# A change to a kernel

A Trainium2 kernel in Tile for eight cores. Each change is traced through the code before it is run; then its result is given, and at the end why.

## The inputs

From the reference program:

~~~python
kernel_name = 'mk_seq_postln_d1_jaxref_r8_c85992'
~~~

The reference program's inputs, by name, type and shape, before any split over the cores:

~~~text
L0_attn_h: bfloat16 [4, 1024, 128]
L0_attn_ln_w: bfloat16 [2, 128]
L0_attn_ln_b: bfloat16 [2, 128]
L0_attn_Wk: bfloat16 [2, 128, 128]
L0_attn_Wv: bfloat16 [2, 128, 128]
L0_attn_Wr: bfloat16 [2, 128, 128]
L0_attn_Wo: bfloat16 [2, 128, 128]
L0_ffn_router_w: bfloat16 [128, 8]
L0_ffn_router_b: bfloat16 [8]
L0_ffn_w_c_fc: bfloat16 [8, 128, 512]
L0_ffn_b_c_fc: bfloat16 [8, 1, 512]
L0_ffn_w_gate: bfloat16 [8, 128, 512]
L0_ffn_b_gate: bfloat16 [8, 1, 512]
L0_ffn_w_c_proj: bfloat16 [8, 512, 128]
L0_ffn_b_c_proj: bfloat16 [8, 1, 128]
~~~

## The kernel

This version passes the check below.

~~~python
import numpy as np
import concourse.bass as bass
import concourse.tile as tile
from concourse import mybir
from concourse.replica_groups import get_cc_xor_peer_info
F32 = mybir.dt.float32
F16 = mybir.dt.float16
BF16 = mybir.dt.bfloat16
ALU = mybir.AluOpType
ACTF = mybir.ActivationFunctionType
AX = mybir.AxisListType
ENG = mybir.EngineType
NE = 4
CAP = 307
CP = 308
SP_ = 384
D = 128
CH = 256
NCH = 2
NT = 8
def input_shard_spec():
    batch = ("core_a", "core_b")
    return {
        "L0_attn_h": (batch, "hbm", None),
        "L0_ffn_w_c_fc": ("hbm", None, None),
        "L0_ffn_b_c_fc": ("hbm", None, None),
        "L0_ffn_w_gate": ("hbm", None, None),
        "L0_ffn_b_gate": ("hbm", None, None),
        "L0_ffn_w_c_proj": ("hbm", None, None),
        "L0_ffn_b_c_proj": ("hbm", None, None),
    }
class Env:
    pass
class Ordered:
    def __init__(self, tc, eng):
        self.tc, self.eng = tc, eng
    def __getattr__(self, name):
        f = getattr(self.eng, name)
        return lambda *a, **k: self.tc.keep_in_program_order(f(*a, **k))
def kernel(tc, ins, outs):
    nc = tc.nc
    g = Env()
    g.out = outs[0]
    with (
        tc.sbuf_pool(name="const", bufs=1) as cp,
        tc.sbuf_pool(name="work", bufs=3) as wp,
        tc.tile_pool(name="dram", bufs=1, space=bass.MemoryType.DRAM) as dp,
    ):
        g.cp, g.wp, g.dp = cp, wp, dp
        _load(tc, nc, ins, g)
        with tc.collective(replica_groups=[list(range(8))], shared_outs=g.shared, sems=8) as cc:
            with tc.psum_pool(name="ps1", bufs=1) as pp:
                _mix(tc, nc, cc, g, pp)
            with tc.psum_pool(name="ps2", bufs=1, reuse_waits="tile") as pp:
                _moe(tc, nc, cc, g, pp)
def _load(tc, nc, ins, g):
    cp = g.cp
    nc.scalar.preload_act_table_set("natural_log_exp_and_others")
    hb = g.hb = cp.tile([128, NCH, 2, D], BF16, name="hb")
    hsrc = ins["L0_attn_h"][0].rearrange("(c p j) d -> p c j d", c=NCH, p=128)
    nc.sync.dma_start(out=hb[:, 0], in_=hsrc[:, 0])
    nc.scalar.dma_start(out=hb[:, 1], in_=hsrc[:, 1])
    w_raw = g.w_raw = cp.tile([128, 4, 2, D], BF16, name="w_raw")
    def wload(eng, k, nm):
        eng.dma_start(out=w_raw[:, k], in_=ins[nm].rearrange("l e d -> e l d"))
    fvec = g.fvec = cp.tile([32, D], BF16, name="fvec")
    lnw = g.lnw = cp.tile([128, 2, D], BF16, name="lnw")
    lnb = g.lnb = cp.tile([128, 2, D], BF16, name="lnb")
    idx = g.idx = cp.tile([128, 2 * CH], F32, name="idx")
    nc.gpsimd.memset(lnb[:], 0.0)
    one2 = g.one2 = cp.tile([128, 128], BF16, name="one2")
    nc.gpsimd.memset(one2[:], 1.0)
    nc.gpsimd.iota(idx[:], pattern=[[1, 2 * CH]], base=1, channel_multiplier=0, allow_small_or_imprecise_dtypes=True)
    nc.sync.dma_start(out=lnw[:].rearrange("p l d -> p (l d)"), in_=ins["L0_attn_ln_w"][:, :].flatten().partition_broadcast(128))
    wload(nc.scalar, 1, "L0_attn_Wv")
    wload(nc.sync, 0, "L0_attn_Wk")
    wload(nc.scalar, 2, "L0_attn_Wr")
    nc.sync.dma_start(out=lnb[0:1].rearrange("p l d -> p (l d)"), in_=ins["L0_attn_ln_b"][:, :].flatten().unsqueeze(0))
    wload(nc.sync, 3, "L0_attn_Wo")
    nc.sync.dma_start(out=fvec[0:16], in_=ins["L0_ffn_b_c_fc"].rearrange("e o (t p) -> (e o t) p", p=128))
    nc.sync.dma_start(out=fvec[16:32], in_=ins["L0_ffn_b_gate"].rearrange("e o (t p) -> (e o t) p", p=128))
    rw = cp.tile([128, 8], BF16, name="rw")
    rb = g.rb = cp.tile([128, 8], BF16, name="rb")
    nc.sync.dma_start(out=rw[:], in_=ins["L0_ffn_router_w"][:, :])
    nc.sync.dma_start(out=rb[:], in_=ins["L0_ffn_router_b"][:].partition_broadcast(128))
    pid_s = nc.sync.partition_id()
    h4 = (pid_s % 2) * 4
    g.hs = (1 - pid_s % 2, pid_s % 2)
    rwl = g.rwl = cp.tile([128, 2, NE], BF16, name="rwl")
    rbl = g.rbl = cp.tile([128, 2, NE], BF16, name="rbl")
    wfc = g.wfc = cp.tile([128, NE, 512], BF16, name="wfc")
    wga = g.wga = cp.tile([128, NE, 512], BF16, name="wga")
    wpr = g.wpr = cp.tile([128, NE, 4, D], BF16, name="wpr")
    nc.sync.dma_start(out=wga[:], in_=ins["L0_ffn_w_gate"].rearrange("e c h -> c e h"))
    nc.sync.dma_start(out=wfc[:], in_=ins["L0_ffn_w_c_fc"].rearrange("e c h -> c e h"))
    for k, o4 in enumerate((h4, 4 - h4)):
        nc.sync.dma_start(out=rwl[:, k], in_=ins["L0_ffn_router_w"][:, bass.ds(o4, 4)])
        nc.sync.dma_start(out=rbl[:, k], in_=ins["L0_ffn_router_b"][bass.ds(o4, 4)].partition_broadcast(128))
    bpr = g.bpr = cp.tile([128, D], BF16, name="bpr")
    gT = g.gT = cp.tile([128, 2, 512], BF16, name="gT")
    pin = g.pin = tc.keep_in_program_order
    g.carry = [cp.tile([128, 1], F32, name="carry%d" % l) for l in range(2)]
    for l in range(2):
        nc.gpsimd.memset(g.carry[l][:], 0.0)
    identf = g.identf = cp.tile([128, 128], F32, name="identf")
    nc.gpsimd.memset(identf[:], 0.0)
    nc.gpsimd.affine_select(out=identf[:], in_=identf[:], compare_op=ALU.not_equal, fill=1.0, base=0,
                            pattern=[[-1, 128]], channel_multiplier=1)
    identb = g.identb = cp.tile([128, 128], BF16, name="identb")
    nc.gpsimd.memset(identb[:], 0.0)
    nc.gpsimd.affine_select(out=identb[:], in_=identb[:], compare_op=ALU.not_equal, fill=1.0, base=0,
                            pattern=[[-1, 128]], channel_multiplier=1)
    zf = g.zf = cp.tile([128, 512], BF16, name="zf")
    g.zf_ins = g.pin(nc.vector.memset(zf[:], 0.0))
    eps = g.eps = cp.tile([128, 1], F32, name="eps")
    pin(nc.vector.memset(eps[:], 1e-5))
    decay = g.decay = cp.tile([128, CH], F32, name="decay")
    for k in range(2):
        pin(nc.vector.memset(decay[:, k * D:(k + 1) * D], 0.95))
    g.hv4 = (nc.vector.partition_id() % 2) * 4
    identh = g.identh = cp.tile([128, 128], F16, name="identh")
    nc.gpsimd.tensor_copy(identh[:], identf[:])
    nc.gpsimd.memset(bpr[:], 0.0)
    lows = g.lows = cp.tile([128, 128], BF16, name="lows")
    nc.gpsimd.memset(lows[:], 0.0)
    g.lgp = cp.tile([128, NT, 8], F32, name="lgp")
    g.x1a = cp.tile([128, NT, D], BF16, name="x1a")
    g.recv1 = [cp.tile([128, 2 * D], BF16, name="recv1_%d" % c) for c in range(2)]
    g.recv2 = [cp.tile([128, 8, 2 * D], BF16, name="recv2_%d" % c) for c in range(2)]
    g.shared = [g.carry[0][:], g.carry[1][:], g.lgp[:], g.x1a[:], g.recv1[0][:], g.recv1[1][:], g.recv2[0][:], g.recv2[1][:]]
    g.wpr_load = lambda: nc.sync.dma_start(out=wpr[:], in_=ins["L0_ffn_w_c_proj"].rearrange("e (t p) c -> p e t c", p=128))
    nc.sync.dma_start(out=bpr[4:8], in_=ins["L0_ffn_b_c_proj"].rearrange("e o c -> (e o) c"))
    g.rw = rw
def _late_consts(tc, nc, g):
    cp, lows = g.cp, g.lows
    P = Ordered(tc, nc.gpsimd)
    P.affine_select(out=lows[:], in_=lows[:], compare_op=ALU.is_gt, fill=-1.0, base=0, pattern=[[1, 128]],
                    channel_multiplier=-1)
    iot = g.iot = cp.tile([128, CP], F16, name="iot")
    P.iota(iot[:], pattern=[[1, CP]], base=0, channel_multiplier=0, allow_small_or_imprecise_dtypes=True)
    sidx = g.sidx = cp.tile([128, 5], F32, name="sidx")
    P.iota(sidx[:, 0:3], pattern=[[128, 3]], base=0, channel_multiplier=1, allow_small_or_imprecise_dtypes=True)
    P.iota(sidx[:, 3:5], pattern=[[128, 2]], base=64, channel_multiplier=1, allow_small_or_imprecise_dtypes=True)
    P.iota(sidx[64:128, 2:3], pattern=[[0, 1]], base=0, channel_multiplier=1, allow_small_or_imprecise_dtypes=True)
    P.affine_select(out=sidx[0:64, 2:3], in_=sidx[0:64, 2:3], compare_op=ALU.is_gt, fill=-7.0, base=CAP - 256,
                    pattern=[[0, 1]], channel_multiplier=-1)
    P.affine_select(out=sidx[:, 4:5], in_=sidx[:, 4:5], compare_op=ALU.is_gt, fill=-7.0, base=CAP - 192,
                    pattern=[[0, 1]], channel_multiplier=-1)
    rmask = g.rmask = cp.tile([128, NE, 2 * NT], BF16, name="rmask")
    P.memset(rmask[:], 1.0)
    P.memset(rmask[:, :, 0:1], 0.0)
    g.a = []
    for e in range(NE):
        a = cp.tile([128, 4, SP_], BF16, name="a%d" % e)
        if e % 2:
            P.memset(a[:, :, 0:64], 0.0)
            P.memset(a[:, :, 64 + CAP:SP_], 0.0)
        else:
            P.memset(a[:, :, CAP:SP_], 0.0)
        g.a.append(a)
def _gate_consts(tc, nc, g):
    cp, P = g.cp, Ordered(tc, nc.gpsimd)
    low = -1e30
    msk = cp.tile([128, 2, 2, 5, 8], F32, name="msk")
    P.memset(msk[:, 0], low)
    P.memset(msk[:, 1], 0.0)
    for v, x in ((0, 0.0), (1, low)):
        for pr in range(2):
            P.memset(msk[:, v, pr, 0:2, 2 * pr:2 * pr + 1], x)
            P.memset(msk[:, v, pr, 3:5, 2 * pr + 1:2 * pr + 2], x)
            P.memset(msk[0:64, v, pr, 2, 2 * pr:2 * pr + 1], x)
            P.memset(msk[64:128, v, pr, 2, 2 * pr + 1:2 * pr + 2], x)
    gc = g.gc = cp.tile([128, 2, 2, 5, 8], F32, name="gc")
    rb = g.rbl[:].rearrange("p k e -> p (k e)").unsqueeze(1).to_broadcast([128, 20, 8])
    P.tensor_tensor(gc[:].rearrange("p v q t e -> p (v q t) e"), msk[:].rearrange("p v q t e -> p (v q t) e"), rb, ALU.add)
def _slot_consts(tc, nc, g):
    cp, P = g.cp, Ordered(tc, nc.gpsimd)
    P.memset(g.gT[:], 0.0)
    xd = g.xd = cp.tile([128, NE, SP_], BF16, name="xd")
    for e in range(NE):
        if e % 2:
            P.memset(xd[:, e, 0:64], 0.0)
            P.memset(xd[:, e, 64 + CAP:SP_], 0.0)
        else:
            P.memset(xd[:, e, CAP:SP_], 0.0)
class _Stats:
    def __init__(self, tc, nc, wp, g, n):
        self.tc, self.nc, self.g = tc, nc, g
        self.st = wp.tile([128, n, 6], F32, name="st")
        self.mv = wp.tile([128, n, 2], F32, name="mv")
        self.ve = wp.tile([128, n], F32, name="ve")
        self.rs = wp.tile([128, n], F32, name="rs")
        self.pin = tc.keep_in_program_order
    def bn(self, i, src):
        return self.pin(self.nc.vector.bn_stats(self.st[:, i], src))
    def aggr(self, i, n=1):
        for k in range(i, i + n):
            x = self.pin(self.nc.vector.bn_aggr(self.mv[:, k], self.st[:, k]))
        return x
    def root(self, i, n):
        act = self.nc.scalar.activation
        self.pin(act(self.ve[:, i:i + n], self.mv[:, i:i + n, 1], ACTF.Ln, bias=self.g.eps[:, 0:1]))
        return self.pin(act(self.rs[:, i:i + n], self.ve[:, i:i + n], ACTF.Exp, scale=-0.5))
    def root_act(self, i, n):
        return self.pin(self.nc.scalar.activation(self.ve[:, i:i + n], self.mv[:, i:i + n, 1], ACTF.Sqrt, bias=self.g.eps[:, 0:1]))
    def recip(self, i, n):
        self.pin(self.nc.vector.reciprocal(self.rs[:, i:i + n], self.ve[:, i:i + n]))
def _neg_mean(nc, wp, pin, mv, rs):
    n = rs.shape[1]
    nm = wp.tile([128, n], F32, name="nm")
    pin(nc.vector.scalar_tensor_tensor(nm[:], mv[:, :, 0], -1.0, rs[:], ALU.mult, ALU.mult))
    return nm
def _mix(tc, nc, cc, g, pp):
    cp, wp = g.cp, g.wp
    hb, identf, identb, decay = g.hb, g.identf, g.identb, g.decay
    def psT(name, shape=(128, 512), dt=F32):
        return pp.tile(list(shape), dt, name=name, tag="T", bufs=3)
    def psK(name, shape=(128, 512), dt=F32):
        return pp.tile(list(shape), dt, name=name, tag="K", bufs=2)
    def psW(name, shape=(128, 512), dt=F32):
        return pp.tile(list(shape), dt, name=name, tag="W", bufs=2)
    pin = g.pin
    F = pp.tile([128, 512], F32, name="F", tag="F", bufs=1)
    dk = cp.tile([128, 2 * CH], F32, name="dk")
    pin(nc.scalar.activation(dk[:], g.idx[:], ACTF.Copy, scale=-float(np.log(0.95))))
    def fill(after, n):
        for _ in range(n):
            m = nc.tensor.matmul(F[:], lhsT=g.zf[:, 0:128], rhs=g.zf[:], start=True, stop=True)
            tc.add_manual_dep(m.ins, after.ins.name, mybir.DependencyInfo(mybir.DependencyClass.Sync,
                                                                         mybir.DependencyReason.DATA), reason="fill")
            pin(m)
    g.fill = fill
    fill(g.zf_ins, 7)
    x1f = g.x1f = cp.tile([128, 4, D], F32, name="x1f")
    W = [psW("W%d" % c) for c in range(NCH)]
    Wx = [w[:, 0:272].rearrange("p (j d) -> p j d", j=2) for w in W]
    Wv, zv = [w[:, :, 0:D] for w in Wx], [w[:, :, D:136] for w in Wx]
    V, A, mm, tr = nc.vector, nc.scalar, nc.tensor.matmul, nc.tensor.transpose
    wT = cp.tile([128, 3, 2, D], BF16, name="wT")
    woT = cp.tile([128, 2, 136], F32, name="woT")
    wo32 = cp.tile([128, 2, D], F32, name="wo32")
    neg = cp.tile([128, 128], BF16, name="neg")
    rwc = cp.tile([128, 8], F32, name="rwc")
    rw2 = cp.tile([128, 2, 8], F16, name="rw2")
    hT = cp.tile([128, 4, D], BF16, name="hT")
    pin(A.activation(neg[:], g.one2[:], ACTF.Copy, scale=-1.0 / D))
    pw = psT("pw", (128, 1024), BF16)
    pwv = pw[:, 0:768].rearrange("p (k l d) -> p k l d", k=3, l=2)
    def wtr(ks):
        for k in ks:
            for l in range(2):
                pin(tr(pwv[:, k, l], g.w_raw[:, k, l], identb[:]))
    wtr((1, 0))
    def normed(l):
        src = [hb[:, c] if l == 0 else Wv[c] for c in range(NCH)]
        t = _Stats(tc, nc, wp, g, 4)
        xc = wp.tile([128, NCH, 2, D], F32, name="xc")
        xn = wp.tile([128, NCH, 2, D], F32, name="xn")
        pt = [psT("pt"), psT("pt")]
        def center(i):
            c, j = divmod(i, 2)
            pin(V.scalar_tensor_tensor(xc[:, c, j], src[c][:, j], t.mv[:, i, 0:1], g.lnw[:, l], ALU.subtract, ALU.mult))
        def scaled(i):
            c, j = divmod(i, 2)
            if i < 2:
                pin(A.activation(xn[:, c, j], xc[:, c, j], ACTF.Copy, scale=t.rs[:, i:i + 1]))
            else:
                pin(V.tensor_scalar(xn[:, c, j], xc[:, c, j], t.rs[:, i:i + 1], None, ALU.mult))
        t.bn(0, src[0][:, 0])
        k = t.bn(1, src[0][:, 1])
        if l:
            fill(k, 3)
        t.aggr(0, 2)
        t.root(0, 2)
        t.bn(2, src[1][:, 0])
        center(0)
        k = t.bn(3, src[1][:, 1])
        if l:
            fill(k, 2)
        center(1)
        t.aggr(2, 2)
        scaled(0)
        scaled(1)
        t.root(2, 2)
        center(2)
        center(3)
        scaled(2)
        scaled(3)
        if l == 0:
            _late_consts(tc, nc, g)
        else:
            _gate_consts(tc, nc, g)
        for c in range(NCH):
            ptv = pt[c][:, 0:CH].rearrange("d (p j) -> d j p", j=2)
            for j in range(2):
                pin(tr(ptv[:, j], xn[:, c, j], identf[:]))
                pin(mm(ptv[:, j], lhsT=g.lnb[:, l], rhs=g.one2[:], start=False, stop=True, skip_group_check=True))
            if l == 0 and c == 0:
                wtr((2,))
                pin(V.tensor_copy(wT[:, :, 0], pwv[:, :, 0]))
        return pt
    def kvr(l, pt):
        hi = [wp.tile([128, CH], F16, name="hi") for c in range(NCH)]
        lo = [wp.tile([128, CH], F16, name="lo") for c in range(NCH)]
        pk = [psK("pk") for c in range(NCH)]
        for c in range(NCH):
            pin(A.activation(hi[c][:], pt[c][:, 0:CH], ACTF.Copy))
            pin(V.tensor_tensor(lo[c][:], pt[c][:, 0:CH], hi[c][:], ALU.subtract))
        dst = [[pk[c][:, 0:CH], pk[c][:, CH:2 * CH], pt[c][:, CH:2 * CH]] for c in range(NCH)]
        def part(c, k, x, first, last):
            pin(mm(dst[c][k], lhsT=wT[:, k, l], rhs=x[c][:], start=first, stop=last, skip_group_check=True))
        for c in range(NCH):
            for k in (1, 0):
                part(c, k, hi, k == 1, False)
            if c:
                part(0, 2, hi, True, False)
                part(0, 2, lo, False, True)
            for k in (1, 0):
                part(c, k, lo, False, True)
        part(1, 2, hi, True, False)
        part(1, 2, lo, False, True)
        return dst
    def gates(l, kvs, rp):
        ex = [wp.tile([128, CH], F32, name="ex") for c in range(NCH)]
        lg = [wp.tile([128, CH], F32, name="lg") for c in range(NCH)]
        th = [wp.tile([128, CH], F32, name="th") for c in range(NCH)]
        ld = [wp.tile([128, CH], F32, name="ld") for c in range(NCH)]
        q = [wp.tile([128, CH], F32, name="q", bufs=4) for c in range(NCH)]
        def ex_(c):
            pin(A.activation(ex[c][:], kvs[c][2], ACTF.Exp, scale=-1.0))
        def lg_(c):
            pin(A.activation(lg[c][:], ex[c][:], ACTF.Ln, bias=1.0))
            g.q = pin(nc.gpsimd.tensor_tensor(ld[c][:], lg[c][:], dk[:, c * CH:(c + 1) * CH], ALU.add))
        def th_(c):
            g.th = pin(A.activation(th[c][:], lg[c][:], ACTF.Exp, scale=-1.0))
        def q_(c):
            g.th = pin(A.activation(q[c][:], ld[c][:], ACTF.Exp, scale=-1.0))
        vs = [evac(kvs[0][1])]
        ex_(0)
        vs.append(evac(kvs[1][1]))
        if l == 0:
            pin(A.activation(rwc[:], rp, ACTF.Copy))
            pin(A.activation(rw2[:, 0], rp, ACTF.Copy, scale=2.0))
            for k in range(2):
                pin(mm(wr[:, k], lhsT=wo32[:, k], rhs=rwc[:], start=True, stop=True))
        lg_(0)
        ex_(1)
        lg_(1)
        th_(0)
        th_(1)
        if l == 0:
            pin(A.activation(woT[:, :, D:136], wr, ACTF.Copy))
        q_(0)
        q_(1)
        return vs, list(zip(th, q))
    def evac(v):
        vs = wp.tile([128, CH], F32, name="vs")
        g.last = pin(A.activation(vs[:], v, ACTF.Copy))
        return vs
    def prod(k, v, vs):
        kv = wp.tile([128, CH], F32, name="kv")
        g.last = pin(V.tensor_tensor(kv[:], k, vs[:], ALU.mult))
        return kv
    def scan(kv, S_prev):
        S = wp.tile([128, CH], F32, name="S", bufs=4)
        init = 0.0 if S_prev is None else S_prev[:, CH - 1:CH]
        g.last = pin(V.tensor_tensor_scan(S[:], decay[:, 0:CH], kv[:], init, ALU.mult, ALU.add))
        return S
    def gated(th, S):
        y0 = wp.tile([128, CH], F32, name="y0", bufs=4)
        g.last = pin(V.tensor_tensor(y0[:], th[:], S[:], ALU.mult))
        return y0
    def back(l, c, y0, q):
        y = wp.tile([128, CH], F32, name="y")
        g.y = pin(V.scalar_tensor_tensor(y[:], q[:], g.carry[l][:], y0[:], ALU.mult, ALU.add))
        yv = y[:].rearrange("e (p j) -> e j p", j=2)
        for j in range(2):
            pin(mm(Wx[c][:, j], lhsT=yv[:, j], rhs=woT[:, l], start=False, stop=True, skip_group_check=True))
    def carry(l, S):
        for arm in tc.SwitchCoreId([ENG.Pool]):
            r = arm.logical % 8
            peer = get_cc_xor_peer_info(arm.logical, 1, node_id_4=arm.node_id_4)
            if r % 2 == 0:
                cc.remote_dma(g.carry[l][:], S[:, CH - 1:CH], remote_sem=cc.sems[l], pid=peer.peer_pid,
                              routing_id=peer.peer_routing_id, dma_engine_mask=peer.peer_dma_mask)
            else:
                cc.wait_inc(cc.sems[l], bin(peer.peer_dma_mask).count("1"), acquire=[g.carry[l][:]])
    wr = W[1][:, 304:320].rearrange("p (l e) -> p l e", l=2)
    for l in range(2):
        pt = normed(l)
        S, yq = [None] * NCH, [None] * NCH
        kvs = kvr(l, pt)
        if l == 0:
            for k in range(2):
                pin(tr(pw[:, 768 + k * 128:896 + k * 128], g.w_raw[:, 3, k], identb[:]))
        if l == 0:
            rp = W[1][:, 288:296]
            pin(A.activation(wo32[:], g.w_raw[:, 3], ACTF.Copy, scale=0.05))
            pin(mm(rp, lhsT=identb[:], rhs=g.rw[:], start=True, stop=False))
            pin(mm(rp, lhsT=neg[:], rhs=g.rw[:], start=False, stop=True))
        vs, gt = gates(l, kvs, rp)
        if l == 0:
            ph = psK("ph", (128, 1024), BF16)
            for i in range(4):
                pin(tr(ph[:, i * 128:(i + 1) * 128], hb[:, i // 2, i % 2], identb[:]))
            pin(A.activation(woT[:, :, 0:D], pw[:, 768:1024].rearrange("p (l d) -> p l d", l=2), ACTF.Copy, scale=0.05))
        fill(g.last, 2)
        if l == 0:
            for c in range(NCH):
                pin(mm(Wv[c], lhsT=identb[:], rhs=hb[:, c], start=True, stop=False, skip_group_check=True))
        for c in range(NCH):
            S[c] = scan(prod(kvs[c][0], kvs[c][1], vs[c]), S[c - 1] if c else None)
        fill(g.last, 2)
        with tc.issue_after(g.q.ins):
            carry(l, S[NCH - 1])
        if l == 0:
            pin(A.activation(hT[:].rearrange("p i d -> p (i d)"), ph[:, 0:512], ACTF.Copy))
            pin(A.activation(wT[:, :, 1], pwv[:, :, 1], ACTF.Copy))
            with tc.issue_after(g.q.ins):
                _slot_consts(tc, nc, g)
        else:
            for c in range(NCH):
                pin(mm(Wv[c], lhsT=identb[:], rhs=hb[:, c], start=False, stop=False, skip_group_check=True))
            for i in range(4):
                for k in range(2):
                    pin(mm(zv[i // 2][:, i % 2], lhsT=hT[:, i], rhs=rw2[:, k], start=False, stop=False, skip_group_check=True))
        for c in range(NCH):
            yq[c] = (gated(gt[c][0], S[c]), gt[c][1])
            if c and l == 0:
                m = g.wpr_load()
                tc.add_manual_dep(m.ins, g.last.ins.name, mybir.DependencyInfo(mybir.DependencyClass.Sync,
                                                                              mybir.DependencyReason.DATA), reason="late load")
        for c in range(NCH):
            back(l, c, *yq[c])
        if l == 0:
            with tc.issue_after(g.y.ins):
                pin(V.scalar_tensor_tensor(rw2[:, 1], rwc[:], 2.0, rw2[:, 0], ALU.mult, ALU.subtract))
    hv4 = g.hv4
    fcols = g.fcols = cp.tile([128, 32], F32, name="fcols")
    pf = psK("pf", (128, 1024), BF16)
    nc.tensor.transpose(pf[:, 0:32], g.fvec[:], identb[0:32, 0:32])
    nc.scalar.activation(fcols[:], pf[:, 0:32], ACTF.Copy)
    with tc.issue_after(g.th.ins):
        pin(nc.scalar.preload_act_table_set("sqrt_and_others"))
    x1o = g.x1a[:, bass.ds((nc.scalar.partition_id() % 2) * 4, 4)]
    t = _Stats(tc, nc, wp, g, 4)
    x = wp.tile([128, NCH, 2, D], F32, name="x2")
    mv, rs = t.mv, t.rs
    zr = wp.tile([128, 4, 8], F32, name="zr")
    def scaled(c):
        i = slice(2 * c, 2 * c + 2)
        pin(V.tensor_tensor(zr[:, i], zv[c], rs[:, i].unsqueeze(2).to_broadcast([128, 2, 8]), ALU.mult))
    t.bn(0, Wv[0][:, 0])
    t.bn(1, Wv[0][:, 1])
    t.aggr(0, 2)
    t.root_act(0, 2)
    t.bn(2, Wv[1][:, 0])
    t.bn(3, Wv[1][:, 1])
    k = t.aggr(2, 2)
    t.root_act(2, 2)
    fill(k, 3)
    t.recip(0, 2)
    scaled(0)
    t.recip(2, 2)
    scaled(1)
    for c in range(NCH):
        pin(A.activation(x[:, c], Wv[c], ACTF.Copy))
    k = pin(V.tensor_tensor(g.lgp[:, bass.ds(hv4, 4)], zr[:], g.rb[:].unsqueeze(1).to_broadcast([128, 4, 8]), ALU.add))
    fill(k, 5)
    nm = _neg_mean(nc, wp, pin, mv, rs)
    for i in range(4):
        k = pin(A.activation(x1o[:, i], x[:, i // 2, i % 2], ACTF.Identity, bias=nm[:, i:i + 1], scale=rs[:, i:i + 1]))
    def swap(sem, pairs, acquire):
        for arm in tc.SwitchCoreId([ENG.Pool]):
            peer = get_cc_xor_peer_info(arm.logical, 1, node_id_4=arm.node_id_4)
            dst, src = pairs(arm.logical % 2)
            cc.remote_dma(dst, src, remote_sem=sem, pid=peer.peer_pid, routing_id=peer.peer_routing_id,
                          dma_engine_mask=peer.peer_dma_mask)
            cc.wait_inc(sem, bin(peer.peer_dma_mask).count("1"), acquire=acquire)
    def own(buf):
        def pairs(h):
            v = buf[:, 4 * h:4 * h + 4].rearrange("p i d -> p (i d)")
            return v, v
        return pairs
    swap(cc.sems[2], own(g.lgp), [g.lgp[:]])
    swap(cc.sems[3], own(g.x1a), [g.x1a[:]])
    for i in range(4):
        with tc.issue_after(k.ins):
            k = pin(A.activation(x1f[:, i], x[:, i // 2, i % 2], ACTF.Identity, bias=nm[:, i:i + 1], scale=rs[:, i:i + 1]))
def _moe(tc, nc, cc, g, pp):
    cp, wp, dp = g.cp, g.wp, g.dp
    lgp, identh, x1f, fcols = g.lgp, g.identh, g.x1f, g.fcols
    x1b = [g.x1a[:, i] for i in range(NT)]
    def psA(name, shape=(128, 512), dt=F32):
        return pp.tile(list(shape), dt, name=name, tag="A", bufs=3)
    def psB(name, shape=(128, 512), dt=F32):
        return pp.tile(list(shape), dt, name=name, tag="B", bufs=3)
    O = [pp.tile([128, 2, 2, D], F32, name="O%d" % c, tag="O%d" % c, bufs=1) for c in range(2)]
    def fill(after, n):
        for _ in range(n):
            m = nc.tensor.matmul(O[0][:], lhsT=g.zf[:, 0:128], rhs=g.zf[:], start=True, stop=False, skip_group_check=True)
            tc.add_manual_dep(m.ins, after.ins.name, mybir.DependencyInfo(mybir.DependencyClass.Sync,
                                                                         mybir.DependencyReason.DATA), reason="fill")
            pin(m)
    pin = g.pin
    V, A = nc.vector, nc.scalar
    pin(A.preload_act_table_set("silu_and_others"))
    pin(nc.tensor.matmul(O[1][:], lhsT=g.zf[:, 0:128], rhs=g.hb[:], start=True, stop=False, skip_group_check=True))
    def addx1(i):
        pin(nc.tensor.matmul(O[i // 2][:, 1, i % 2], lhsT=g.identf[:], rhs=x1f[:, i], start=False, stop=False, skip_group_check=True))
    def small(shape, name, dt=F32):
        return cp.tile([128, *shape], dt, name=name)
    oh = small([NE, 2, NT], "oh", BF16)
    bc4 = lambda a: a.unsqueeze(2).to_broadcast([128, NT, NE])
    hv4 = g.hv4
    mx8 = small([NT, 8], "mx8")
    for i in range(NT):
        k = pin(V.max(mx8[:, i], lgp[:, i]))
        if i == 0:
            fill(k, 2)
    m1, m2 = mx8[:, :, 0], mx8[:, :, 1]
    pin(V.tensor_tensor(oh[:, :, 0].rearrange("p e i -> p i e"), lgp[:, :, bass.ds(hv4, NE)], bc4(m1), ALU.is_equal))
    pin(V.tensor_tensor(oh[:, :, 1].rearrange("p e i -> p i e"), lgp[:, :, bass.ds(hv4, NE)], bc4(m2), ALU.is_equal))
    ohe = oh[:].rearrange("p e k i -> p e (k i)")
    ohv = ohe.rearrange("p e (q j) -> p e q j", j=2)
    pi = small([NE, 2 * NT], "pi", BF16)
    pin(V.tensor_tensor_scan(pi[:].rearrange("p e q -> p (e q)"), g.rmask[:].rearrange("p e q -> p (e q)"),
                             ohe.rearrange("p e q -> p (e q)"), 0.0, ALU.mult, ALU.add))
    dm = small([NT], "dm")
    pth = small([NT], "pth")
    pin(V.tensor_tensor(dm[:], m1, m2, ALU.subtract))
    pb = psB("pbase")
    pbv = pb[:, 0:64].rearrange("p (e q j) -> p j e q", j=2, q=8)
    half = lambda j: ohv[:, :, :, j]
    for j in range(2):
        for i in range(2):
            pin(nc.tensor.matmul(pbv[:, j], lhsT=g.lows[:], rhs=half(i), start=(i + j == 0), stop=False, skip_group_check=True))
    pin(nc.tensor.matmul(pbv[:, 1], lhsT=g.identb[:], rhs=half(0), start=False, stop=False, skip_group_check=True))
    for j in range(2):
        pin(nc.tensor.matmul(pbv[:, j], lhsT=g.one2[:], rhs=pi[:].rearrange("p e (q j) -> p e q j", j=2)[:, :, :, 1], start=False,
                             stop=True, skip_group_check=True))
    cm = small([NE, 2, NT], "cm")
    flat = lambda a: a[:].rearrange("p e k i -> p (e k i)")
    k = nc.vector.scalar_tensor_tensor(flat(cm), pb[:, 0:64], 1.0, flat(oh), ALU.add, ALU.mult)
    addx1(0)
    posd = small([NE, NT], "posd")
    pin(V.scalar_tensor_tensor(posd[:], cm[:, :, 0], -1.0, cm[:, :, 1], ALU.add, ALU.add))
    pg = small([NE, NT], "pg", F16)
    drow = dp.tile([NE, 2, 512], F16, name="drow")
    grow = dp.tile([2, NE, 2, 512], BF16, name="grow")
    def rows(dst, src, ident, n, dt, name):
        pt = psB("prow", (n, 1024), dt)
        pin(nc.tensor.transpose(pt[:, 0:128], src, ident))
        sb = cp.tile([n, 128], dt, name=name)
        pin(nc.scalar.activation(sb[:], pt[:, 0:128], ACTF.Copy))
        nc.sync.dma_start(out=dst, in_=sb[:])
    pos = cp.tile([128, NE, 2, 512], F16, name="pos")
    def positions():
        rows(drow.rearrange("e h (i p) -> (e h i) p", p=128), pg[:].rearrange("p e i -> p (e i)"), identh[:], 32, F16, "prw")
        for pr in range(2):
            for s, h in enumerate(g.hs):
                src = drow[2 * pr:2 * pr + 2, bass.ds(h, 1)].rearrange("e h t -> e (h t)")
                nc.sync.dma_start(out=pos[:, 2 * pr:2 * pr + 2, s], in_=src.partition_broadcast(128))
    gT = g.gT
    p12 = small([2, NT], "p12")
    g12 = small([NE, 2, NT], "g12")
    gg = small([2, NE, NT], "gg", BF16)
    def over_a():
        pin(nc.scalar.activation(pth[:], dm[:], ACTF.Tanh, scale=0.5))
    def over_b():
        pin(V.tensor_scalar(p12[:, 0], pth[:], 0.5, 0.5, ALU.mult, ALU.add))
        pin(V.tensor_scalar(p12[:, 1], pth[:], -0.5, 0.5, ALU.mult, ALU.add))
    def over_c():
        pin(V.tensor_tensor(g12[:].rearrange("p e k i -> p e (k i)"), ohe,
                            p12[:].rearrange("p k i -> p (k i)").unsqueeze(1).to_broadcast([128, NE, 2 * NT]), ALU.mult))
    def over_d():
        pin(V.tensor_tensor(gg[:, 1], g12[:, :, 0], g12[:, :, 1], ALU.add))
    def over_e():
        pin(V.scalar_tensor_tensor(gg[:, 0], posd[:], float(CAP) - 1.5, gg[:, 1], ALU.is_gt, ALU.mult))
    def over_f():
        rows(grow.rearrange("q e h (i p) -> (q e h i) p", p=128), gg[:].rearrange("p q e i -> p (q e i)"), g.identb[:], 64, BF16, "grw")
        for s, h in enumerate(g.hs):
            nc.sync.dma_start(out=gT[4:8, s], in_=grow[1, :, bass.ds(h, 1)].rearrange("e h t -> e (h t)"))
    Sm = cp.tile([128, NE, NT, CP], BF16, name="Sm")
    xd = g.xd
    P = cp.tile([128, 2, 5, 2, 512], BF16, name="P")
    gs = cp.tile([128, 2, 5], F32, name="gs")
    def onehot(e, i, eng=None):
        x = (eng or V).tensor_scalar(Sm[:, e, i], g.iot[:], posd[:, e, i:i + 1], None, ALU.is_equal)
        if eng is None:
            pin(x)
    acc = {}
    def dispatch(e, i):
        if i == 0:
            acc[e] = psB("acc")
        pin(nc.tensor.matmul(acc[e][:, 0:CAP], lhsT=x1b[i], rhs=Sm[:, e, i, 0:CAP], start=(i == 0), stop=(i == NT - 1)))
    def dispatched(e):
        off = 64 * (e % 2)
        pin(nc.scalar.activation(xd[:, e, off:off + CAP], acc[e][:, 0:CAP], ACTF.Copy))
    us = {}
    def hidden(n):
        e, t = divmod(n, 4)
        off = 64 * (e % 2)
        pga = psA("pga")
        ph = psA("ph")
        pin(nc.tensor.matmul(pga[:, 0:CAP], lhsT=g.wga[:, e, t * 128:(t + 1) * 128], rhs=xd[:, e, off:off + CAP], start=True, stop=True))
        pin(nc.tensor.matmul(ph[:, 0:CAP], lhsT=g.wfc[:, e, t * 128:(t + 1) * 128], rhs=xd[:, e, off:off + CAP], start=True, stop=True))
        gsb = wp.tile([128, CP], F32, name="gsb")
        pin(nc.scalar.activation(gsb[:, 0:CAP], pga[:, 0:CAP], ACTF.Identity, bias=fcols[:, 16 + n:17 + n]))
        u = us[n] = wp.tile([128, CP], F32, name="u")
        pin(V.scalar_tensor_tensor(u[:, 0:CAP], ph[:, 0:CAP], fcols[:, n:n + 1], gsb[:, 0:CAP], ALU.add, ALU.mult))
    def silu(n):
        e, t = divmod(n, 4)
        off = 64 * (e % 2)
        pin(nc.scalar.activation(g.a[e][:, t, off:off + CAP], us[n][:, 0:CAP], ACTF.Silu))
    sg = {}
    def gates_a(pr):
        pgs = psB("pgs")
        parts = (((0, 0),), ((0, 1),), ((0, 2), (1, 0)), ((1, 1),), ((1, 2),))
        for ti, part in enumerate(parts):
            for n, (eo, ch) in enumerate(part):
                pin(nc.tensor.matmul(pgs[:, ti * 8:ti * 8 + 8], lhsT=xd[:, 2 * pr + eo, ch * 128:(ch + 1) * 128],
                                     rhs=g.rwl[:].rearrange("p k e -> p (k e)"), start=(n == 0), stop=(n == len(part) - 1)))
        zb = wp.tile([128, 2, 5, 8], F32, name="zb")
        pin(V.tensor_tensor(zb[:].rearrange("p v t e -> p v (t e)"), pgs[:, 0:40].unsqueeze(1).to_broadcast([128, 2, 40]),
                            g.gc[:, :, pr].rearrange("p v t e -> p v (t e)"), ALU.add))
        sg[pr] = zb
    def gates_b(pr):
        mx = wp.tile([128, 2, 5], F32, name="mx")
        pin(V.tensor_reduce(mx[:], sg[pr][:], AX.X, ALU.max))
        sg[pr] = mx
    def gates_c(pr):
        df = wp.tile([128, 5], F32, name="df")
        pin(V.tensor_tensor(df[:], sg[pr][:, 0], sg[pr][:, 1], ALU.subtract))
        sg[pr] = df
    def gates_t(pr):
        df = sg[pr]
        tg = wp.tile([128, 5], F32, name="tg")
        pin(nc.scalar.activation(tg[:], df[:], ACTF.Tanh, scale=0.5))
        sg[pr] = tg
    def gates_d(pr):
        pin(V.tensor_scalar(gs[:, pr], sg[pr][:], 0.5, 0.5, ALU.mult, ALU.add))
    prow = ((0, 0, 128, 0), (1, 0, 128, 0), (2, 0, 64, 0), (2, 64, 128, 1), (3, 0, 128, 1), (4, 0, 128, 1))
    def pbuild(pr, k, eng=None):
        ti, r0, r1, eo = prow[k]
        x = (eng or V).tensor_scalar(P[r0:r1, pr, ti], pos[r0:r1, 2 * pr + eo], g.sidx[r0:r1, ti:ti + 1],
                                     gs[r0:r1, pr, ti:ti + 1], ALU.is_equal, ALU.mult)
        if eng is None:
            pin(x)
    def last(pr, odd):
        row, ti = (114, 4) if odd else (50, 2)
        for s, h in enumerate(g.hs):
            nc.sync.dma_start(out=P[row:row + 1, pr, ti, s], in_=grow[0, 2 * pr + odd:2 * pr + odd + 1, bass.ds(h, 1)].rearrange("e h t -> e (h t)"))
    v = lambda p, i: p[:, i * 128:(i + 1) * 128]
    o = [cp.tile([128, 5, D], BF16, name="o%d" % pr) for pr in range(2)]
    po = {}
    def project(e, t):
        pr, odd = divmod(e, 2)
        if not odd and t == 0:
            po[pr] = (psB("po1"), psB("po2"))
        po1, po2 = po[pr]
        tiles = ((v(po2, 0), False), (v(po2, 1), False), (v(po2, 2), False)) if odd else \
            ((v(po1, 0), True), (v(po1, 1), False), (v(po2, 0), True))
        for n, (dst, first) in enumerate(tiles):
            pin(nc.tensor.matmul(dst, lhsT=g.a[e][:, t, n * 128:(n + 1) * 128], rhs=g.wpr[:, e, t], start=first and t == 0,
                                 stop=(t == 3), skip_group_check=True))
    def projected(e):
        pr, odd = divmod(e, 2)
        po1, po2 = po[pr]
        if odd:
            pin(nc.scalar.activation(o[pr][:, 2:5], po2[:, 0:384].rearrange("p (c d) -> p c d", c=3), ACTF.Copy))
        else:
            pin(nc.scalar.activation(o[pr][:, 0:2], po1[:, 0:256].rearrange("p (c d) -> p c d", c=2), ACTF.Copy))
    def combine(pr, tiles, halves=(0, 1), part=range(4)):
        for s in halves:
            for i in part:
                for ti in tiles:
                    pin(nc.tensor.matmul(O[i // 2][:, s, i % 2], lhsT=P[:, pr, ti, s, i * 128:(i + 1) * 128], rhs=o[pr][:, ti], start=False,
                                         stop=(pr == 1 and ti == 4), skip_group_check=True))
    def biases(s):
        for i in range(4):
            pin(nc.tensor.matmul(O[i // 2][:, s, i % 2], lhsT=gT[:, s, i * 128:(i + 1) * 128], rhs=g.bpr[:], start=False, stop=False,
                                 skip_group_check=True))
    onehot(0, 7, nc.gpsimd)
    onehot(1, 6, nc.gpsimd)
    onehot(1, 7, nc.gpsimd)
    for i in range(NT):
        onehot(3, i, nc.gpsimd)
    for i in range(NT):
        if i < 7:
            onehot(0, i)
        dispatch(0, i)
        if i == 0:
            pin(V.tensor_copy(pg[:], posd[:]))
    over_a()
    dispatched(0)
    positions()
    for i in range(6):
        onehot(1, i)
        if i > 1:
            (over_b, over_c, over_d, over_e)[i - 2]()
    for i in range(2):
        dispatch(1, i)
    for n in range(16):
        hidden(n)
        if n:
            silu(n - 1)
        if n < 4:
            onehot(2, 2 * n)
            onehot(2, 2 * n + 1)
        if n < 2:
            for i in range(2 + 3 * n, 5 + 3 * n):
                dispatch(1, i)
        if n == 1:
            over_f()
        if n == 2:
            dispatched(1)
        if 2 <= n < 6:
            dispatch(2, 2 * (n - 2))
            dispatch(2, 2 * (n - 2) + 1)
        if 3 <= n < 6:
            addx1(n - 2)
        if n == 3:
            gates_a(0)
        if n == 4:
            gates_b(0)
            gates_c(0)
        if n == 5:
            gates_t(0)
            gates_d(0)
            pbuild(0, 4, nc.gpsimd)
        if n == 6:
            dispatched(2)
        if 6 <= n < 10:
            pbuild(0, (2, 5, 0, 1)[n - 6])
            dispatch(3, 2 * (n - 6))
            dispatch(3, 2 * (n - 6) + 1)
        if n == 6:
            last(0, 0)
        if n == 7:
            last(0, 1)
            project(0, 0)
            project(0, 1)
        if n == 8:
            project(0, 2)
            project(0, 3)
        if n == 9:
            projected(0)
            project(1, 0)
            project(1, 1)
        if n == 10:
            dispatched(3)
            pbuild(0, 3)
            project(1, 2)
            project(1, 3)
            combine(0, (0,))
        if n == 11:
            projected(1)
            gates_a(1)
            gates_b(1)
            gates_c(1)
            combine(0, (1,))
        if n == 12:
            gates_t(1)
            gates_d(1)
            pbuild(1, 4, nc.gpsimd)
            pbuild(1, 2)
            last(1, 0)
            biases(0)
            combine(0, (2,))
        if n == 13:
            pbuild(1, 5)
            last(1, 1)
            project(2, 0)
            project(2, 1)
        if n == 14:
            pbuild(1, 0)
            combine(0, (3,))
        if n == 15:
            pbuild(1, 1)
            pbuild(1, 3)
            project(2, 2)
            project(2, 3)
            projected(2)
            combine(0, (4,))
            project(3, 0)
            project(3, 1)
            biases(1)
            project(3, 2)
            combine(1, (0,), (0,))
    silu(15)
    project(3, 3)
    projected(3)
    combine(1, (0,), (1,))
    combine(1, (1,))
    pb16 = cp.tile([128, 4, D], BF16, name="pb16")
    combine(1, (2, 3, 4), (0,), (0, 1))
    pin(A.activation(pb16[:, 0:2], O[0][:, 0], ACTF.Copy))
    pin(A.preload_act_table_set("sqrt_and_others"))
    combine(1, (2, 3, 4), (0,), (2, 3))
    pin(V.tensor_copy(pb16[:, 2:4], O[1][:, 0]))
    combine(1, (2, 3, 4), (1,))
    s1 = (cc.sems[4], cc.sems[7])
    for arm in tc.SwitchCoreId([ENG.Pool]):
        peer = get_cc_xor_peer_info(arm.logical, 1, node_id_4=arm.node_id_4)
        for c in range(2):
            cc.remote_dma(g.recv1[c][:], pb16[:, 2 * c:2 * c + 2].rearrange("p i d -> p (i d)"), remote_sem=s1[c],
                          pid=peer.peer_pid, routing_id=peer.peer_routing_id, dma_engine_mask=peer.peer_dma_mask)
        for c in range(2):
            cc.wait_inc(s1[c], bin(peer.peer_dma_mask).count("1"), acquire=[g.recv1[c][:]])
    of = g.out.rearrange("b (h c p j) d -> c p (b h) (j d)", h=2, c=2, p=128)
    yo = [cp.tile([128, 2, D], BF16, name="yo%d" % c) for c in range(2)]
    z = cp.tile([128, 2, 2, D], F32, name="z")
    zc = cp.tile([128, 2, 2, D], F32, name="zc")
    t = _Stats(tc, nc, wp, g, 4)
    def total(c):
        pin(V.tensor_tensor(z[:, c].rearrange("p j d -> p (j d)"), O[c][:, 1].rearrange("p j d -> p (j d)"), g.recv1[c][:], ALU.add))
    def center(c):
        for j in range(2):
            pin(V.tensor_scalar(zc[:, c, j], z[:, c, j], t.mv[:, 2 * c + j, 0:1], None, ALU.subtract))
    def emit(c):
        i = 2 * c
        pin(A.activation(yo[c][:, 0], zc[:, c, 0], ACTF.Copy, scale=t.rs[:, i:i + 1]))
        pin(V.tensor_scalar(yo[c][:, 1], zc[:, c, 1], t.rs[:, i + 1:i + 2], None, ALU.mult))
    oc = cp.tile([128, 2 * D], F32, name="oc")
    pin(A.activation(oc[:], O[1][:, 1].rearrange("p j d -> p (j d)"), ACTF.Copy))
    nc.gpsimd.tensor_tensor(z[:, 1].rearrange("p j d -> p (j d)"), oc[:], g.recv1[1][:], ALU.add)
    total(0)
    t.bn(0, z[:, 0, 0])
    t.bn(1, z[:, 0, 1])
    t.aggr(0, 2)
    t.root_act(0, 2)
    center(0)
    t.recip(0, 2)
    t.bn(2, z[:, 1, 0])
    emit(0)
    t.bn(3, z[:, 1, 1])
    t.aggr(2, 2)
    t.root_act(2, 2)
    center(1)
    t.recip(2, 2)
    emit(1)
    for c in range(2):
        for arm in tc.SwitchCoreId([ENG.Pool, ENG.SP] + [ENG.Activation] * c):
            r = arm.logical % 8
            tot = 0
            if r:
                peer = get_cc_xor_peer_info(arm.logical, r, node_id_4=arm.node_id_4)
                cc.remote_dma(g.recv2[c][:, r], yo[c][:].rearrange("p j d -> p (j d)"), remote_sem=cc.sems[5 + c],
                              pid=peer.peer_pid, routing_id=peer.peer_routing_id, dma_engine_mask=peer.peer_dma_mask)
            else:
                (nc.scalar if c else nc.sync).dma_start(out=of[c, :, 0], in_=yo[c][:].rearrange("p j d -> p (j d)"))
                for q in range(1, 8):
                    peer = get_cc_xor_peer_info(arm.logical ^ q, q, node_id_4=arm.node_id_4)
                    tot += bin(peer.peer_dma_mask).count("1")
                cc.wait_inc(cc.sems[5 + c], tot, acquire=[g.recv2[c][:]])
                nc.sync.dma_start(out=of[c, :, 1:8], in_=g.recv2[c][:, 1:8])
~~~

## The check

Each version is built for the chip and then run in the instruction-level simulator with its race detector on. The run must end, and the outputs must be finite and agree with the reference within bounds. A version can fail by a data race, a semaphore race, a deadlock, NaN or inf, wrong values, a read of memory that it has not written, or a refusal by the build. The simulator fills memory that was never written with NaN and refuses most reads of bytes that still belong to an earlier tile. Tile gives a tile its slot at its first write; tiles of one tag take their slots in the order in which the code first writes them, while other ready work may be reordered; a deadlock over slots is found when the kernel is built.

## Change 1, to the kernel above

~~~diff
--- before.py
+++ after.py
@@ -327,7 +327,7 @@
         ld = [wp.tile([128, CH], F32, name="ld") for c in range(NCH)]
         q = [wp.tile([128, CH], F32, name="q", bufs=4) for c in range(NCH)]
         def ex_(c):
-            pin(A.activation(ex[c][:], kvs[c][2], ACTF.Exp, scale=-1.0))
+            pin(A.activation(ex[c][:], kvs[c][2], ACTF.Exp, scale=-2000.0))
         def lg_(c):
             pin(A.activation(lg[c][:], ex[c][:], ACTF.Ln, bias=1.0))
             g.q = pin(nc.gpsimd.tensor_tensor(ld[c][:], lg[c][:], dk[:, c * CH:(c + 1) * CH], ALU.add))
~~~

### Trace

1. The diff has one hunk. In `gates`, `ex_(c)` changes the immediate `scale` of the Exp activation from -1.0 to -2000.0. It reads `kvs[c][2]`, which is `pt[c][:, CH:2 * CH]` in PSUM (tag "T"), and writes `ex[c]`, a [128, 256] F32 tile in the work pool. No buffer, tag, semaphore, shape or index changes.

2. Ordering and space. The instruction keeps its operands, its engine and its place under `pin`. The `scale` stays an immediate, and the Trainium skill (ScalarE: Activation LUTs) states ACTIVATE computes `func(scale * in + bias)` with immediate or pointer scale. Nothing there creates a race, a wait or a slot need. Exp and Ln remain in the set loaded by `preload_act_table_set("natural_log_exp_and_others")`. Closed.

3. What is r? `dst[c][2]` receives `part(c, 2, hi, True, False)` and `part(c, 2, lo, False, True)`, so it is Wr applied to the normalised h, per channel and token. In the passing code, `ex = exp(-r)`, `lg = ln(1 + ex)`, `th = exp(-lg) = 1/(1+exp(-r)) = sigmoid(r)`. With the change, `th` becomes sigmoid(2000 r), unless the exponential overflows.

4. Can it overflow? Question: does any r reach below about -88.7/2000 = -0.0444? The fp32 maximum is about 3.4e38, and ln of that is 88.72. The input draws come from `setup_float32`, whose body is not printed, so the spread of r cannot be read exactly. The normalised rows have variance 1 times `lnw`, and r sums 128 products. With weights of standard deviation 0.02, r has deviation about 0.02*sqrt(128) = 0.23; with 1/sqrt(128), about 1. Only weights below roughly 0.001 would keep all of 128 x 512 values per layer above -0.0444. So for ordinary scales a large share of the elements, around 40 percent or more, have -2000 r > 88.7.

5. First trip, l = 0, c = 0, an element r = -0.2: scale * in = 400. The profile's high threshold is passed, since exp(400) is outside fp32. The skill's page on activation tables says such an x' selects the high saturation cubic. The natural result is +Inf in `ex[0]`. An element r = +0.2 gives exp(-400) = 0, finite.

6. What follows an inf? `lg_(0)` computes `ln(1 + inf) = inf` in `lg`. The Pool add `ld = lg + dk` gives inf. `th_` computes `exp(-1.0 * inf)`; the skill states -Inf gives 0 for exp, so `th` = 0, and `q = exp(-inf) = 0`. Thus the inf is absorbed at the end of the gate: `y0 = th * S = 0`, `y = q * carry + y0 = 0`, both finite provided S and carry are finite. S comes from `prod` and `scan`, which read kvs[c][0] and `vs`, neither touched.

7. Does the inf count as a failure on the way? The check says that the outputs must be finite, and lists NaN or inf among the failures. An inf in `ex`, `lg` and `ld` is written by instructions well before any output. If the simulator stops at a non-finite result, the failure is inf at the first `ex_(0)`. If it only looks at outputs, step 6 gives finite outputs and step 8 decides. The printed text does not say at which point finiteness is tested, though the memory fill of NaN for unwritten bytes is useful chiefly where non-finite values are noticed on reading.

8. If the inf passed unnoticed: `th` is a step function of r, 0 or 1, instead of sigmoid(r) near 0.5. For r = 0.2 the correct value is 0.55 and the changed one is 1; for r = -0.2 it is 0.45 against 0. The time-mix output y is off by about its own size per element. `woT` scales by 0.05 on the Wo side, and the result is added to hb twice over, then normalised; the router logits `zr` come from the same sum. Routing by `V.max` and `ALU.is_equal`, and the capacity ranks, would shift for close tokens. Closed as a wrong-value danger behind the first.

9. Rest of the path: `g.q`, `g.th` and `g.last` still name the same instructions, so the manual dependencies hold. The second layer, l = 1, repeats step 5.

10. Weighing. No ordering or build fault exists. The magnitude 2000 drives exp past fp32 for every r below -0.0444, which comes first, in `ex[0]` on every schedule; wrong values come second, should inf be let through. The forecast is inf arising in `ex` on the way, with finite but wrong outputs as the alternative and a pass unlikely.

Verdict before the run: it produces NaN or inf (chance of passing: 4 in 100).

### Result

The version produced NaN or inf.

~~~text
concourse.bass_interp.WorkerFailure: Worker process crashed during simulation: 1 (exit code 1), 2 (exit code 1), 3 (exit code 1), 4 (exit code 1), 5 (exit code 1), 6 (exit code 1), 7 (exit code 1), 8 (exit code 1)
Worker 1 raised bass_rust.NonfiniteError: dt.float32@pt_215_set+256:[[512, 128], [1, 256]]_acted has 16271 nonfinite elements, 49.6551513671875%
(The other workers' errors are in this exception's `raised`, and on stderr.)
~~~

## Why change 1 failed

Another version passed the same check. Against the failing version:

~~~diff
--- before.py
+++ after.py
@@ -112,6 +112,8 @@
                             pattern=[[-1, 128]], channel_multiplier=1)
     zf = g.zf = cp.tile([128, 512], BF16, name="zf")
     g.zf_ins = g.pin(nc.vector.memset(zf[:], 0.0))
+    g.b80 = cp.tile([128, 1], F32, name="b80")
+    nc.gpsimd.memset(g.b80[:], 80.0)
     eps = g.eps = cp.tile([128, 1], F32, name="eps")
     pin(nc.vector.memset(eps[:], 1e-5))
     decay = g.decay = cp.tile([128, CH], F32, name="decay")
@@ -326,8 +328,11 @@
         th = [wp.tile([128, CH], F32, name="th") for c in range(NCH)]
         ld = [wp.tile([128, CH], F32, name="ld") for c in range(NCH)]
         q = [wp.tile([128, CH], F32, name="q", bufs=4) for c in range(NCH)]
+        rl = [wp.tile([128, CH], F32, name="rl") for c in range(NCH)]
+        def rl_(c):
+            pin(A.activation(rl[c][:], kvs[c][2], ACTF.Relu, bias=g.b80[:, 0:1]))
         def ex_(c):
-            pin(A.activation(ex[c][:], kvs[c][2], ACTF.Exp, scale=-2000.0))
+            pin(A.activation(ex[c][:], rl[c][:], ACTF.Exp, bias=g.b80[:, 0:1], scale=-1.0))
         def lg_(c):
             pin(A.activation(lg[c][:], ex[c][:], ACTF.Ln, bias=1.0))
             g.q = pin(nc.gpsimd.tensor_tensor(ld[c][:], lg[c][:], dk[:, c * CH:(c + 1) * CH], ALU.add))
@@ -336,8 +341,10 @@
         def q_(c):
             g.th = pin(A.activation(q[c][:], ld[c][:], ACTF.Exp, scale=-1.0))
         vs = [evac(kvs[0][1])]
+        rl_(0)
+        vs.append(evac(kvs[1][1]))
         ex_(0)
-        vs.append(evac(kvs[1][1]))
+        rl_(1)
         if l == 0:
             pin(A.activation(rwc[:], rp, ACTF.Copy))
             pin(A.activation(rw2[:, 0], rp, ACTF.Copy, scale=2.0))
@@ -345,8 +352,8 @@
                 pin(mm(wr[:, k], lhsT=wo32[:, k], rhs=rwc[:], start=True, stop=True))
         lg_(0)
         ex_(1)
+        th_(0)
         lg_(1)
-        th_(0)
         th_(1)
         if l == 0:
             pin(A.activation(woT[:, :, D:136], wr, ACTF.Copy))
~~~

The changed line `pin(A.activation(ex[c][:], kvs[c][2], ACTF.Exp, scale=-2000.0))` evaluates exp(-2000 r). The rule is arithmetic: fp32 ends near 3.4e38, whose logarithm is about 88.72, so any r below about -0.0444 overflows.

The message names a float32 operand at offset 256 with 256 columns, suffix `_acted`. That is `pt[c][:, CH:2 * CH]`, which is `kvs[c][2]`, so the offender is the Exp in `ex_`. It counts 16271 of 128 x 256 = 32768 elements, or 49.655 percent: about half of r lies below the limit. Which chunk and layer is not named; likely the first, `ex_(0)` at layer 0.

The passing kernel was protected by `scale=-1.0`, where overflow needs r below about -88.7. The repair restores that scale and clamps: `rl_` forms max(r + 80, 0) with `g.b80`, and Exp computes exp(80 - rl), at most exp(80), about 5.5e34. Finite and again equal to exp(-r) for r above -80, so it cures the overflow.

Where Ln maps +Inf to +Inf, the later Exp gives 0 (the skill's value for -Inf), leaving a finite but steeper gate, sigmoid(2000 r); its output error is not run.

On a chip the overflow raises no error by itself, and only the checker objects to the non-finite elements.

The trace in hindsight. The forecast was right. Step 4 decided it, with step 5 placing the +Inf in `ex`.

Step 4 rested on the unprinted body of `setup_float32` and guessed weight scales; its "40 percent or more" is borne out by 49.655 percent. Step 7 left open where finiteness is tested; the message settles that the activation's result is tested itself, before any output. Step 6 takes ln(+Inf) as +Inf.

The second fault, the step-like gate of step 8, was never reached in the run. The passing version does not have it, since its Exp has `scale=-1.0`.

To carry over. When a change enlarges the scale of an Exp, divide about 88.7 by the new factor and compare that with the spread of the input, and count an infinity in an intermediate as a failure even if later operations would absorb it.
